# Last pair's softmax normalisation: reciprocals of the denominators moved to the value rows by DMA

A Trainium2 kernel in raw Bass, reviewed for correctness before it was run.

## The reference

~~~python
import numpy as np
import jax
import jax.numpy as jnp
def _softmax(x, axis=-1):
    return jax.nn.softmax(x, axis=axis)
def _gelu(x):
    return jax.nn.gelu(x, approximate=True)
def _silu(x):
    return jax.nn.silu(x)
def _sigmoid(x):
    return jax.nn.sigmoid(x)
def _layernorm(x, axis=-1, eps=1e-05):
    m = jnp.mean(x, axis=axis, keepdims=True)
    v = jnp.var(x, axis=axis, keepdims=True)
    return (x - m) / jnp.sqrt(v + eps)
def _scatter_add(tgt, idx, src, axis=0):
    return tgt.at[idx].add(src)
def _segment_sum(src, seg, n):
    return jax.ops.segment_sum(src, seg, n)
kernel_name = 'mk_prb_d1_jaxref_r2_d10c29'
def setup_inputs(seed: int=0):
    np.random.seed(seed)
    _w = jnp.asarray
    def _L0_attn_setup():
        import jax, jax.numpy as jnp
        import numpy as np
        B, S, D, H = (4, 1024, 512, 16)
        HD = D // H
        key = jax.random.key(seed)
        ks = jax.random.split(key, 5)
        s = 1.0 / np.sqrt(D)
        return {'x': jax.random.normal(ks[0], (B, S, D), dtype=jnp.float32), 'W_attn': jax.random.normal(ks[1], (D, 3 * D), dtype=jnp.float32) * s, 'b_attn': jnp.zeros((3 * D,), dtype=jnp.float32), 'W_proj': jax.random.normal(ks[2], (D, D), dtype=jnp.float32) * s, 'b_proj': jnp.zeros((D,), dtype=jnp.float32)}
    _L0_attn_in = _L0_attn_setup()
    def _L0_ffn_setup():
        import jax, jax.numpy as jnp
        import numpy as np
        BLOCK = 16
        _GRID = jnp.array([0.0, 0.5, 1.0, 1.5, 2.0, 3.0, 4.0, 6.0], dtype=jnp.float32)
        _MID = jnp.array([0.25, 0.75, 1.25, 1.75, 2.5, 3.5, 5.0], dtype=jnp.float32)
        def fp4_quant_dequant(x):
            shape = x.shape
            xb = x.reshape(shape[:-1] + (shape[-1] // BLOCK, BLOCK))
            scale = jnp.max(jnp.abs(xb), axis=-1, keepdims=True) / 6.0
            scale = jnp.maximum(scale, jnp.float32(1e-12))
            xn = xb / scale
            idx = jnp.searchsorted(_MID, jnp.abs(xn))
            q = _GRID[idx] * jnp.sign(xn) * scale
            return q.reshape(shape)
        def fp4_linear(x, w):
            xq = fp4_quant_dequant(x)
            wq = fp4_quant_dequant(w)
            return jnp.einsum('bsk,nk->bsn', xq, wq)
        key = jax.random.key(seed)
        k1, k2, k3, k4 = jax.random.split(key, 4)
        H, I = (512, 1408)
        x = jax.random.normal(k1, (4, 2048, H), dtype=jnp.float32)
        w_gate = jax.random.normal(k2, (I, H), dtype=jnp.float32) * 0.02
        w_up = jax.random.normal(k3, (I, H), dtype=jnp.float32) * 0.02
        w_down = jax.random.normal(k4, (H, I), dtype=jnp.float32) * 0.02
        return {'x': x, 'w_gate': w_gate, 'w_up': w_up, 'w_down': w_down}
    _L0_ffn_in = _L0_ffn_setup()
    _d = {'L0_attn_x': _L0_attn_in['x'], 'L0_attn_W_attn': _L0_attn_in['W_attn'], 'L0_attn_b_attn': _L0_attn_in['b_attn'], 'L0_attn_W_proj': _L0_attn_in['W_proj'], 'L0_attn_b_proj': _L0_attn_in['b_proj'], 'L0_ffn_w_gate': _L0_ffn_in['w_gate'], 'L0_ffn_w_up': _L0_ffn_in['w_up'], 'L0_ffn_w_down': _L0_ffn_in['w_down']}
    _x0 = _d['L0_attn_x']
    _d['L0_attn_x'] = jax.random.normal(jax.random.fold_in(jax.random.key(seed), 1), (8, 1024, 512), dtype=_x0.dtype)
    del _x0
    return _d
def reference(L0_attn_x, L0_attn_W_attn, L0_attn_b_attn, L0_attn_W_proj, L0_attn_b_proj, L0_ffn_w_gate, L0_ffn_w_up, L0_ffn_w_down):
    def _L0_attn_ref(x, W_attn, b_attn, W_proj, b_proj):
        import jax, jax.numpy as jnp
        import numpy as np
        B, S, D, H = (4, 1024, 512, 16)
        HD = D // H
        Bx, Sx, Dx = x.shape
        qkv = x @ W_attn + b_attn
        q, k, v = jnp.split(qkv, 3, axis=-1)
        q = q.reshape(Bx, Sx, H, HD).transpose(0, 2, 1, 3)
        k = k.reshape(Bx, Sx, H, HD).transpose(0, 2, 1, 3)
        v = v.reshape(Bx, Sx, H, HD).transpose(0, 2, 1, 3)
        att = jnp.einsum('bhqd,bhkd->bhqk', q, k) * HD ** (-0.5)
        causal = jnp.tril(jnp.ones((Sx, Sx), dtype=bool))
        att = jnp.where(causal[None, None], att, -jnp.inf)
        att = jax.nn.softmax(att, axis=-1)
        y = jnp.einsum('bhqk,bhkd->bhqd', att, v)
        y = y.transpose(0, 2, 1, 3).reshape(Bx, Sx, Dx)
        return y @ W_proj + b_proj
    def _L0_ffn_ref(x, w_gate, w_up, w_down):
        import jax, jax.numpy as jnp
        import numpy as np
        BLOCK = 16
        _GRID = jnp.array([0.0, 0.5, 1.0, 1.5, 2.0, 3.0, 4.0, 6.0], dtype=jnp.float32)
        _MID = jnp.array([0.25, 0.75, 1.25, 1.75, 2.5, 3.5, 5.0], dtype=jnp.float32)
        def fp4_quant_dequant(x):
            shape = x.shape
            xb = x.reshape(shape[:-1] + (shape[-1] // BLOCK, BLOCK))
            scale = jnp.max(jnp.abs(xb), axis=-1, keepdims=True) / 6.0
            scale = jnp.maximum(scale, jnp.float32(1e-12))
            xn = xb / scale
            idx = jnp.searchsorted(_MID, jnp.abs(xn))
            q = _GRID[idx] * jnp.sign(xn) * scale
            return q.reshape(shape)
        def fp4_linear(x, w):
            xq = fp4_quant_dequant(x)
            wq = fp4_quant_dequant(w)
            return jnp.einsum('bsk,nk->bsn', xq, wq)
        gate = fp4_linear(x, w_gate)
        y = fp4_linear(x, w_up)
        h = jax.nn.silu(gate) * y
        return fp4_linear(h, w_down)
    x = L0_attn_x
    xn = _layernorm(x, axis=-1)
    x = x + _L0_attn_ref(xn, L0_attn_W_attn, L0_attn_b_attn, L0_attn_W_proj, L0_attn_b_proj) + _L0_ffn_ref(xn, L0_ffn_w_gate, L0_ffn_w_up, L0_ffn_w_down)
    return x
_drawn_inputs = setup_inputs
def setup_inputs(seed=0):
    import zlib
    import numpy as np
    out = dict(_drawn_inputs(seed))
    spreads = {'L0_attn_b_attn': (0.0, 0.1), 'L0_attn_b_proj': (0.0, 0.1)}
    factors = {}
    for name, (base, spread) in spreads.items():
        noise = np.random.default_rng([zlib.crc32(name.encode()), seed]).standard_normal(out[name].shape)
        drawn = base * np.exp(spread * noise) if base else spread * noise
        out[name] = jnp.asarray(drawn.astype(out[name].dtype))
    for name, factor in factors.items():
        out[name] = (out[name] * factor).astype(out[name].dtype)
    return out
~~~

## The kernel before

This version passed the check below.

Parts that the change does not touch are left out, as marked.

~~~python
from contextlib import ExitStack
import concourse.bass as bass
from concourse import mybir
P = 128
ALU = mybir.AluOpType
ACT = mybir.ActivationFunctionType
AX = mybir.AxisListType
F32 = mybir.dt.float32
F32R = mybir.dt.float32r
BF16 = mybir.dt.bfloat16
HEADS = 16
EPS = 1e-5
MASKED = -1e30
BLK = 16
ROUND = float(2 ** 22)
TIE = 1.0 - 2.0 ** -24
MIN_SCALE = 1e-12
def attention(nc, x, w_attn, b_attn, w_proj, b_proj, qk_scratch, ones_scratch, inv_scratch, acc, norm_stats):
    B, S, D = x.shape
    HD = D // HEADS
    KC = D // P
    ST = S // P
    HG = P // HD
    G = HEADS // HG
    PAIRS = HEADS // 2
    HP = 2 * HD
    QC = 512
    NQ = S // QC
    PER = QC // P
    NQK = 2 * G * NQ
    SCALE = float(HD) ** -0.5
    KS = 3 * HD
    KM = KS + 2
    UNITS = [(c, kt, max(0, kt * P - c * QC)) for c in reversed(range(NQ)) for kt in range((c + 1) * PER)]
    NU = len(UNITS)
    ENDS = [i + 1 for i, (c, kt, _) in enumerate(UNITS) if kt == (c + 1) * PER - 1]
    ST_RING, PT_RING, SLOTS, XR = 3, 3, 4, 4
    TILES = 2 * ST
    TILE = [(h, q) for h in range(2) for t in range(ST // 2) for q in (ST - 1 - t, t)]
    SHARE = [2 if off == 0 else 1 if off < QC - P else 0 for _, _, off in UNITS]
    M_UNIT = ENDS[0] - 1
    EARLY = sum(SHARE[M_UNIT + 1:])
    INV_UNIT = 3
# ... lines 44 to 47 left out
    AHEAD = 2 * NQ
    QK = [(g, r, c) for c in range(NQ) for g in range(AHEAD // 2) for r in range(2)]
    QK += [(g, r, c) for g in range(AHEAD // 2, G) for r in range(2) for c in range(NQ)]
    GROUP0 = max(i for i, (g, _, _) in enumerate(QK) if g == 0) + 1
    OUT = [*range(ST // 2, ST), *range(ST // 2)]
    PROJ = """QK0 QK1 QK2 T4 QK3 T5 V0 T6 V1 T7 V2 QK4 QK5 V3 QK6 V4 QK7 V5
              QK8 QK9 QK10 QK11 QK12 QK13 QK14 QK15 V6 V7""".split()
    PROJ = [(use.rstrip("0123456789"), int(use.lstrip("TQKV"))) for use in PROJ]
    DENSE = PROJ + [("N", t) for t in range(XR)] + [("P", k) for k in range(ST)]
    DN = {use: i for i, use in enumerate(DENSE)}
    ND = len(DENSE)
    assert NQ == 2 and XR == PER and AHEAD == ST - XR and len(QK) == NQK and len(PROJ) == NQK + ST + ST - XR
    assert ND % 2 == 0 and XR % 2 == 0 and (PAIRS * NU * 2) % ST_RING == 0 and (PAIRS * NU) % PT_RING == 0
    with ExitStack() as ctx:
        def sb(name, shape, dt=F32):
            return ctx.enter_context(nc.sbuf_tensor(name, shape, dt))
        def sem(name):
            return ctx.enter_context(nc.semaphore(name))
# ... lines 66 to 74 left out
        stack01 = sb("stack01", [P, 2, 4, S], F32R)
        stage = sb("stage", [P, 2, 2, QC], F32R)
        v = sb("v", [P, ST * PAIRS * 3 * HD + HD])
        pt = sb("pt", [P, PT_RING, 2, QC])
        mx = sb("mx", [P, P])
        mr = sb("mr", [TILES, 2, P], F32R)
        yt = sb("yt", [P, G, S])
        ysum = sb("ysum", [P, NQ, QC])
        den = sb("den", [P, 2 * S // P])
        inv = sb("inv", [P, 2 * S // P])
        res = sb("res", [P, 2, D])
        ob = sb("ob", [P, 2, D])
        ident = sb("ident", [P, P])
        identb = sb("identb", [P, P], BF16)
# ... lines 89 to 92 left out
        ps_dense = ctx.enter_context(nc.psum_tensor("ps_dense", [P, 2, 512], F32))
        ps_s = ctx.enter_context(nc.psum_tensor("ps_s", [P, S], F32))
        ps_st = ctx.enter_context(nc.psum_tensor("ps_st", [P, ST_RING, 512], F32))
        ps_y = ctx.enter_context(nc.psum_tensor("ps_y", [P, QC], F32))
# ... lines 97 to 126 left out
        inv_out = sem("a_inv_out")
        inv_in = sem("a_inv_in")
        last_inverted = sem("a_last_inverted")
        y_div = sem("a_y_div")
        res_in = [sem(f"a_res_in{i}") for i in range(2)]
        o_res = sem("a_o_res")
        o_sum = sem("a_o_sum")
        o_out = [sem(f"a_o_out{i}") for i in range(2)]
        ONE = 1
        LOOPED = [*x_in, bn_part, bn_tile, var_eps, rstd, normed, kept, d_full, t_hi, t_lo, qk_hi, qk_lo, *qk_out,
                  v_done, *stack_in, s_full, s_max, m_full, m_hi, m_lo, m_in, st_full, st_exp, pv_done, y_copy, den_in, inverted,
                  last_inverted, inv_out, inv_in, y_div, *res_in, o_res, o_sum, *o_out]
        DMA = 16
        LOADS = 7
        LOADS_AFTER = {6: 4, 7: 3, 9: 1, 11: 1, 12: 1, 13: 1, 14: 1}
# ... lines 142 to 144 left out
        def stack(p):
            s = p % SLOTS
            return stack01[:, s] if s < 2 else arena[:, s - 2]
        def bank(kind, i):
            return ps_dense[:, DN[kind, i] % 2]
        def v_ones(t, p, h):
            first = (t * PAIRS + p) * 3 * HD + h * HP
            return v[:, first:first + HP]
        def y_rows(p, h):
            first = (p + h) % 2 * HP
            return (first, first + HD, first) if h == 0 else (first, first, first + HD)
        def over_heads():
            return stage[:, 0].rearrange("p a n -> p (a n)")
        def scores_bank(p, n):
            return ps_s[:, :] if p == 0 or n % 2 == 0 else ps_dense[:, 0]
        def y_bank(n):
            return ps_dense[:, 1] if n == 0 else ps_y[:, :]
        def filled(eng, b, kind, i, final=False):
            eng.wait_ge(d_full, b * ND + (ONE + XR + DN[kind, i] + 1 - (XR if final else 0)))
        X_BANK = [t % 2 if t < XR else DN["T", t] % 2 for t in range(ST)]
        HALVES = [(use, half) for use in PROJ for half in (0, 1)][-3 - TILES:-3]
        FIRST = {half: n for n, half in enumerate(HALVES)}
        NEEDS = {("QK", i): (c + 1) * PER for i, (_, _, c) in enumerate(QK)}
# ... lines 168 to 174 left out
        def _(sp):
            for k in range(KC):
                if k >= 2:
                    sp.wait_ge(w_lo, k - 1)
                sp.dma_start(w_stage(k), w_attn[k * P:(k + 1) * P, :]).then_inc(w_load[k % 2], DMA)
            rows = w_proj.rearrange("(k p) n -> p k n", p=P)
            sp.dma_start(wp[HD:P], rows[0:P - HD]).then_inc(b_load, DMA)
            sp.dma_start(wp[0:HD], rows[P - HD:P]).then_inc(b_load, DMA)
            sp.dma_start(bqk[:, :], b_attn[0:2 * D].rearrange("(g p) -> p g", p=P),
                         allow_slow_non_contiguous=True).then_inc(b_load, DMA)
# ... lines 185 to 188 left out
            sp.wait_ge(consts, 1)
            sp.dma_start(ones_scratch.rearrange("o (t n) -> (o t) n", n=HD), v[0:2 * S // HD, 0:HD]).then_inc(ones_out, DMA)
            sp.wait_ge(ones_out, DMA)
            def load_x(b, t):
# ... lines 193 to 196 left out
            def body(b, final):
                for t in range(XR, ST):
                    load_x(b, t)
                def stack_loads(p):
                    g, o = p * 2 // HG, p * 2 % HG * HD
                    loads = [(stack(p)[j * HD:(j + 1) * HD, 2 * r:2 * r + 2],
                              qk_scratch[r, part, g, o:o + HP].rearrange("(h d) n -> d h n", h=2))
                             for r, parts in ((0, (0, 1, 0)), (1, (0, 0, 1))) for j, part in enumerate(parts)]
# ... lines 205 to 217 left out
                for i, (g, r, c) in enumerate(QK):
                    sp.wait_ge(qk_lo, ONE + b * NQK + i + 1)
                    sp.dma_start(qk_scratch[r, :, g, :, c * QC:(c + 1) * QC].rearrange("l p n -> p l n"),
                                 stage[:, i % 2].bitcast(F32)).then_inc(qk_out[i % 2], DMA)
                    if i == GROUP0:
                        sent = sp.snap(ONE + b * (NQK // 2) * DMA + GROUP0 // 2 * DMA)
                        for h in range(2):
                            sp.wait_ge(qk_out[h], sent)
                    for _ in range(LOADS_AFTER.get(i, 0)):
                        load(*waiting.pop(0))
                sent = sp.snap(ONE + b * (NQK // 2) * DMA + (NQK // 2) * DMA)
                for h in range(2):
                    sp.wait_ge(qk_out[h], sent)
                for args in waiting:
                    load(*args)
                maxima(0)
                sp.wait_ge(v_done, ONE + b * ST + ST)
                for p in range(2, SLOTS):
                    for args in stack_loads(p):
                        load(*args)
                def invert(p):
                    sp.wait_ge(y_copy, ONE + b * PAIRS * NQ + (p + 1) * NQ)
                    for h in range(2):
                        for n in range(NQ):
                            first = (h * S + UNITS[ENDS[n] - 1][0] * QC) // den.shape[1]
                            sp.dma_start(den[first:first + QC // den.shape[1], :],
                                         ysum[y_rows(p, h)[2]:y_rows(p, h)[2] + 1, n].rearrange("o (a k) -> o a k", k=den.shape[1]))\
                              .then_inc(den_in, DMA)
                    sp.wait_ge(inverted, ONE + b * (PAIRS - 1) + p + 1)
                    sp.dma_start(inv_scratch.rearrange("h (a k) -> (h a) k", k=den.shape[1]), inv[:, :]).then_inc(inv_out, DMA)
                    sp.wait_ge(inv_out, ONE + b * (PAIRS - 1) * DMA + (p + 1) * DMA)
                    for h in range(2):
                        sp.dma_start(over_heads()[y_rows(p, h)[1]:y_rows(p, h)[1] + HD].bitcast(F32),
                                     inv_scratch[h:h + 1, :].to_broadcast([HD, S])).then_inc(inv_in, DMA)
                for p in range(PAIRS):
                    if p:
                        invert(p - 1)
                    if p + 1 < PAIRS:
                        maxima(p + 1)
                    if p + SLOTS < PAIRS:
                        sp.wait_ge(st_exp, ONE + b * PAIRS * NU * 2 + (p + 1) * NU * 2)
                        for args in stack_loads(p + SLOTS):
                            load(*args)
                    if p + 2 == PAIRS and not final:
                        for t in range(XR):
                            load_x(b + 1, t)
            batches(sp, body)
        @block.gpsimd
        def _(pool):
            pool.memset(ident[:, :], 0.0)
            pool.memset(identb[:, :], 0.0)
            pool.memset(causal[:, :], 0.0)
            pool.memset(mx[:, :], 0.0).then_inc(zeroed, 1)
            pool.memset(eps[:, :], EPS)
            pool.memset(mhalf[:, :], -0.5)
            pool.memset(v[:, :], 1.0).then_inc(consts, 1)
            pool.wait_ge(zeroed, 1)
            for m in (ident, identb):
                pool.affine_select(out=m[:, :], in_=m[:, :], compare_op=ALU.not_equal, fill=1.0,
                                   base=0, pattern=[[-1, P]], channel_multiplier=1)
            pool.affine_select(out=causal[:, :], in_=causal[:, :], compare_op=ALU.is_ge, fill=MASKED,
                               base=0, pattern=[[-1, P]], channel_multiplier=1).then_inc(consts, 1)
            pool.wait_ge(consts, 2)
            pool.wait_ge(b_load, 5 * DMA)
            def inv_std(b, t):
                pool.wait_ge(bn_tile, ONE + b * ST + t + 1)
                nc.gpsimd.tensor_tensor(mv[:, t, 1:2], mv[:, t, 1:2], eps[:, :], ALU.add).then_inc(var_eps, 1)
                pool.wait_ge(var_eps, ONE + b * ST + t + 1)
                nc.gpsimd.tensor_tensor(mv[:, t, 1:2], mv[:, t, 1:2], mhalf[:, :], ALU.pow).then_inc(rstd, 1)
            for t in range(XR):
                inv_std(0, t)
            def body(b, final):
                for t in range(XR, ST):
                    inv_std(b, t)
                def x_and_bias(t):
                    pool.wait_ge(res_in[t % 2], ONE + b * (ST // 2) * DMA + (t // 2 + 1) * DMA)
                    nc.gpsimd.tensor_tensor(res[:, t % 2], res[:, t % 2], bp[:, :], ALU.add).then_inc(o_res, 1)
                for t in range(2):
                    x_and_bias(t)
                pool.wait_ge(o_res, ONE + b * ST + 2)
                for p in range(PAIRS):
                    direct = p == PAIRS - 1
                    if not direct:
                        pool.wait_ge(inv_in, ONE + b * (PAIRS - 1) * 2 * DMA + (p + 1) * 2 * DMA)
                    for n in range(NQ):
                        c = UNITS[ENDS[n] - 1][0]
                        cols = slice(c * QC, (c + 1) * QC)
                        for h in range(2):
                            if direct:
                                pool.wait_ge(last_inverted, ONE + b * NQ * 2 + n * 2 + h + 1)
                            rows = slice(y_rows(p, h)[1], y_rows(p, h)[1] + HD)
                            by = ob[rows, n] if direct else over_heads()[rows, cols].bitcast(F32)
                            nc.gpsimd.tensor_tensor(yt[rows, p * 2 // HG, cols], ysum[rows, n], by,
                                                    ALU.mult).then_inc(y_div, 1)
                    if p == PAIRS - 3 and not final:
                        pool.wait_ge(y_div, ONE + b * PAIRS * NQ * 2 + (p + 1) * NQ * 2)
                        for t in range(XR):
                            inv_std(b + 1, t)
                        pool.wait_ge(rstd, ONE + (b + 1) * ST + XR)
                pool.wait_ge(y_div, ONE + b * PAIRS * NQ * 2 + PAIRS * NQ * 2)
                for t in range(2, ST):
                    x_and_bias(t)
            batches(pool, body)
        @block.vector
        def _(dve):
            for k in range(KC):
                dve.wait_ge(w_hi, k + 1)
                nc.vector.tensor_tensor(wa[:, 1, k], w_stage(k), wa[:, 0, k].bitcast(F32), ALU.subtract).then_inc(w_lo, 1)
            dve.wait_ge(b_load, 5 * DMA)
            dve.wait_ge(consts, 2)
            def stats(b, t):
                dve.wait_ge(x_in[t % XR], ONE + b * (ST // XR) * DMA + (t // XR + 1) * DMA)
                nc.vector.bn_stats(st6[:, t % 2], xs[:, t % XR]).then_inc(bn_part, 1)
                if t == 0:
                    dve.wait_ge(kept, ONE + b)
                dve.wait_ge(bn_part, ONE + b * ST + t + 1)
                nc.vector.memset(carrier[:, :], 0.0)
                nc.vector.bn_aggr(mv[:, t], st6[:, t % 2]).then_inc(bn_tile, 1)
            def norm(b, t):
                dve.wait_ge(rstd, ONE + b * ST + t + 1)
                nc.vector.tensor_scalar(xs[:, t % XR], xs[:, t % XR], mv[:, t, 0:1], mv[:, t, 1:2],
                                        ALU.subtract, ALU.mult).then_inc(normed, 1)
            def low_of_x(b, t):
                dve.wait_ge(t_hi, ONE + b * ST + t + 1)
                cols = slice(t * P, (t + 1) * P)
                nc.vector.tensor_tensor(arena[:, 1, :, cols], ps_dense[:, X_BANK[t]].rearrange("p (k n) -> p k n", k=KC),
                                        arena[:, 0, :, cols].bitcast(F32), ALU.subtract).then_inc(t_lo, 1)
            for t in range(XR):
                stats(0, t)
            for t in range(XR):
                norm(0, t)
            for t in range(XR):
                low_of_x(0, t)
            def body(b, final):
                def row_max(p, n):
                    h, q = TILE[n]
                    dve.wait_ge(s_full, ONE + b * PAIRS * TILES + p * TILES + n + 1)
                    nc.vector.tensor_reduce(mx[:, h * ST + q:h * ST + q + 1], scores_bank(p, n)[:, 0:(q + 1) * P], axis=AX.X,
                                            op=ALU.max, negate=True).then_inc(s_max, 1)
                def split_max(p):
                    dve.wait_ge(m_full, ONE + b * PAIRS + p + 1)
                    dve.wait_ge(m_in, ONE + b * PAIRS * 2 * DMA + p * 2 * DMA)
                    nc.vector.tensor_copy(mr[:, 0], ps_s[0:TILES, 0:P]).then_inc(m_hi, 1)
                    dve.wait_ge(m_hi, ONE + b * PAIRS + p + 1)
                    nc.vector.tensor_tensor(mr[:, 1], ps_s[0:TILES, 0:P], mr[:, 0].bitcast(F32),
                                            ALU.subtract).then_inc(m_lo, 1)
                def leave(p, n):
                    dve.wait_ge(y_div, ONE + b * PAIRS * NQ * 2 + max((p - 1) * NQ * 2 + (n + 1) * 2, 0))
                    dve.wait_ge(pv_done, ONE + b * PAIRS * NU + p * NU + ENDS[n])
                    nc.vector.tensor_copy(ysum[:, n], y_bank(n)).then_inc(y_copy, 1)
                def invert_last(n):
                    dve.wait_ge(o_out[n], ONE + b * (ST // 2) * DMA)
                    dve.wait_ge(y_copy, ONE + b * PAIRS * NQ + (PAIRS - 1) * NQ + n + 1)
                    for h in range(2):
                        _, o, d = y_rows(PAIRS - 1, h)
                        nc.vector.reciprocal(ob[o:o + HD, n], ysum[d:d + HD, n]).then_inc(last_inverted, 1)
                def invert(p):
                    dve.wait_ge(den_in, ONE + b * (PAIRS - 1) * 2 * NQ * DMA + (p + 1) * 2 * NQ * DMA)
                    nc.vector.reciprocal(inv[:, :], den[:, :]).then_inc(inverted, 1)
                def add(k):
                    if k >= 2:
                        dve.wait_ge(o_out[k % 2], ONE + b * (ST // 2) * DMA + (k // 2) * DMA)
                    if k == 1:
                        dve.wait_ge(y_div, ONE + b * PAIRS * NQ * 2 + PAIRS * NQ * 2)
                    dve.wait_ge(o_res, ONE + b * ST + k + 1)
                    filled(dve, b, "P", k, final)
                    nc.vector.tensor_tensor(ob[:, k % 2], bank("P", k), res[:, k % 2], ALU.add).then_inc(o_sum, 1)
                def low_of_qk(i):
                    g, r, c = QK[i]
                    dve.wait_ge(qk_hi, ONE + b * NQK + i + 1)
                    nc.vector.scalar_tensor_tensor(out=stage[:, i % 2, 1], in0=bank("QK", i),
                                                   scalar=bqk[:, r * G + g:r * G + g + 1],
                                                   in1=stage[:, i % 2, 0].bitcast(F32), op0=ALU.add,
                                                   op1=ALU.subtract).then_inc(qk_lo, 1)
                def v_of(t):
                    filled(dve, b, "V", t)
                    dst = v[:, t * PAIRS * 3 * HD:(t + 1) * PAIRS * 3 * HD].rearrange("p (a n) -> p a n", a=PAIRS)
                    nc.vector.tensor_tensor(dst[:, :, HD:3 * HD], bank("V", t).rearrange("p (a n) -> p a n", a=PAIRS),
                                            bv[:, :].rearrange("p (a n) -> p a n", a=PAIRS), ALU.add).then_inc(v_done, 1)
                def keep():
                    dve.wait_ge(rstd, ONE + b * ST + ST)
                    nc.vector.tensor_copy(norm_stats[:, bass.ds(b * ST, ST), :], mv[:, :, :]).then_inc(kept, 1)
                aside = {("QK", 0): [(stats, b, 4)], ("QK", 1): [(norm, b, 4), (stats, b, 5)],
                         ("QK", 2): [(norm, b, 5), (stats, b, 6)], ("QK", 3): [(norm, b, 6), (stats, b, 7)],
                         ("V", 0): [(norm, b, 7), (keep,)]}
                for use in PROJ:
                    kind, i = use
                    if (use, 0) in FIRST:
                        row_max(0, FIRST[use, 0])
                    {"T": lambda t: low_of_x(b, t), "QK": low_of_qk, "V": v_of}[kind](i)
                    if (use, 1) in FIRST:
                        row_max(0, FIRST[use, 1])
                    for step, *args in aside.get(use, []):
                        step(*args)
                    if use == PROJ[-2]:
                        split_max(0)
                for n in range(EARLY):
                    row_max(1, n)
                for p in range(PAIRS):
                    for u in range(NU):
                        tiles = beside(p, u)
                        for n in tiles[:1]:
                            row_max(*n)
                        if u in ENDS:
                            leave(p, ENDS.index(u))
                            if p == PAIRS - 1:
                                invert_last(0)
                        if u == 0 and p:
                            leave(p - 1, NQ - 1)
                        for n in tiles[1:]:
                            row_max(*n)
                        if u == M_UNIT and p + 1 < PAIRS:
                            split_max(p + 1)
                        if u == INV_UNIT and p:
                            invert(p - 1)
                        if p == PAIRS - 1 and not final:
                            if u < XR:
                                stats(b + 1, u)
                            if u in (5, 6):
                                for t in range(XR // 2):
                                    norm(b + 1, u % 5 * XR // 2 + t)
                leave(PAIRS - 1, NQ - 1)
                if not final:
                    for t in range(XR):
                        low_of_x(b + 1, t)
# ... lines 443 to 447 left out
        def _(act):
# ... lines 449 to 459 left out
            def body(b, final):
# ... lines 461 to 477 left out
                for w in range(PAIRS * NU):
                    off = UNITS[w % NU][2]
                    act.wait_ge(pv_done, ONE + b * PAIRS * NU + max(w - PT_RING + 1, 0))
                    for h in range(2):
                        act.wait_ge(st_full, ONE + b * PAIRS * NU * 2 + 2 * w + h + 1)
                        nc.scalar.activation(pt[:, w % PT_RING, h, 0:QC - off],
                                             ps_st[:, (2 * w + h) % ST_RING, 0:QC - off], ACT.Exp,
                                             scale=SCALE).then_inc(st_exp, 1)
                if not final:
                    for t in range(XR):
                        filled(act, b, "N", t)
                        high_of_x(t)
                for k, t in enumerate(OUT):
                    act.wait_ge(o_sum, ONE + b * ST + k + 1)
                    act.dma_start(acc[b, t * P:(t + 1) * P, :], ob[:, k % 2]).then_inc(o_out[k % 2], DMA)
                    if k + 2 < ST:
                        load(k + 2)
# ... lines 495 to 498 left out
        def _(pe):
# ... lines 500 to 512 left out
            def body(b, final):
                def emptied(kind, i):
                    n = DN[kind, i] - 2
                    if n < 0:
                        pe.wait_ge(o_sum, ONE + b * ST)
                        return
                    k, j = DENSE[n - (XR if final and kind == "P" and i < 2 else 0)]
                    if k == "N":
                        pe.wait_ge(t_lo, ONE + (b + 1) * ST + j + 1)
# ... lines 522 to 533 left out
                def scores(p, n):
# ... lines 535 to 537 left out
                    if n == 0:
                        pe.wait_ge(stack_in[p % SLOTS], ONE + b * (PAIRS // SLOTS) * LOADS * DMA
                                   + (p // SLOTS + 1) * LOADS * DMA)
                        pe.wait_ge(m_lo, ONE + b * PAIRS + p)
                    pe.wait_ge(s_max, ONE + b * PAIRS * TILES + p * TILES + max(n - 1, 0) if p else
                               ONE + b * PAIRS * TILES + n)
                    qs = stack(p)[0:KS, h, q * P:(q + 1) * P]
# ... lines 545 to 553 left out
                def transposed_scores(p, u):
                    c, kt, off = UNITS[u]
                    for h in range(2):
                        w = (p * NU + u) * 2 + h
                        pe.wait_ge(st_exp, ONE + b * PAIRS * NU * 2 + max(w - ST_RING + 1, 0))
                        out = ps_st[:, w % ST_RING, 0:QC - off]
                        diagonal = kt >= c * PER
                        last = nc.tensor.matmul(out, stack(p)[0:KM, 2 + h, kt * P:(kt + 1) * P],
                                                stack(p)[0:KM, h, c * QC + off:(c + 1) * QC], start=True,
                                                stop=not diagonal)
                        if diagonal:
                            last = nc.tensor.matmul(out[:, 0:P], causal[:, :], identb[:, :], start=False, stop=True)
                        last.then_inc(st_full, 1)
                def times_v(p, u):
                    c, kt, off = UNITS[u]
                    n = 0 if u < ENDS[0] else 1
                    if kt == 0:
                        pe.wait_ge(y_copy, ONE + b * PAIRS * NQ + max(p * NQ + n - 1, 0))
                    w = p * NU + u
                    pe.wait_ge(st_exp, ONE + b * PAIRS * NU * 2 + 2 * w + 2)
                    for h in range(2):
                        row = y_rows(p, h)[0]
                        last = nc.tensor.matmul(y_bank(n)[row:row + HP, off:QC], v_ones(kt, p, h),
                                                pt[:, w % PT_RING, h, 0:QC - off], start=kt == 0,
                                                stop=kt == (c + 1) * PER - 1)
                    last.then_inc(pv_done, 1)
                split = 0
                for use in PROJ:
# ... lines 582 to 590 left out
                    if kind == "QK":
                        g, r, c = QK[i]
                        split_product(use, lambda l, k: wa[:, l, k, r * D + g * P:r * D + (g + 1) * P],
                                      lambda l, k: arena[:, l, k, c * QC:(c + 1) * QC])
                    else:
                        split_product(use, lambda l, k: arena[:, l, k, i * P:(i + 1) * P],
                                      lambda l, k: wa[:, l, k, 2 * D:3 * D])
# ... lines 598 to 616 left out
                times_v(PAIRS - 1, NU - 1)
                if not final:
                    for t in range(XR):
                        emptied("N", t)
                        if t == 1:
                            pe.wait_ge(y_copy, ONE + b * PAIRS * NQ + (PAIRS - 1) * NQ + 1)
                        transpose_x(b + 1, t)
                for k, t in enumerate(OUT):
                    emptied("P", k)
                    if k % PER == 0:
                        pe.wait_ge(y_div, ONE + b * PAIRS * NQ * 2 + (PAIRS - 1) * NQ * 2 + (k // PER + 1) * 2)
                    for g in range(G):
                        last = nc.tensor.matmul(bank("P", k), yt[:, g, t * P:(t + 1) * P], wp[:, g, :],
                                                start=g == 0, stop=g == G - 1)
                    last.then_inc(d_full, 1)
            batches(pe, body)
def feed_forward(nc, x, w_gate, w_up, w_down, acc, norm_stats, out):
    N, D = x.shape
    F = w_gate.shape[0]
    KC, FC = D // P, F // P
    NT = N // P
    CH = [(f, min(512, F - f)) for f in range(0, F, 512)]
    DR = D // P
    TR = [(f, min(8, FC - f)) for f in range(0, FC, 8)]
    assert len(CH) == 3 and len(TR) == 2
    X_AT = FC * 3 * 2 // 3
    DMA = 16
    ONE = 1
    with ExitStack() as ctx:
        def sb(name, shape, dt=F32):
            return ctx.enter_context(nc.sbuf_tensor(name, shape, dt))
        def sem(name):
            return ctx.enter_context(nc.semaphore(name))
# ... lines 650 to 667 left out
        ps = ctx.enter_context(nc.psum_tensor("f_ps", [P, 3, 2, 512], F32))
        ps_o = ctx.enter_context(nc.psum_tensor("f_ps_o", [P, D], F32))
# ... lines 670 to 692 left out
        LINKS = 5
        def quantise(chain, base, src, t, d, a, sc, scaled, absed, abs_value, done):
# ... lines 695 to 699 left out
            link(nc.vector.tensor_reduce(sc[:, 0], blocks(src), axis=AX.X, op=ALU.max, apply_absolute_value=True))
            link(nc.vector.tensor_scalar(sc[:, 1], sc[:, 0], 1.0 / 6.0, MIN_SCALE, ALU.mult, ALU.max))
            link(nc.vector.reciprocal(sc[:, 2], sc[:, 1]))
            link(nc.vector.tensor_scalar(sc[:, 2], sc[:, 2], TIE, None, ALU.mult))
            nc.vector.tensor_tensor(blocks(t), blocks(src), wide(sc[:, 2]), ALU.mult).then_inc(scaled, 1)
            nc.vector.wait_ge(absed, abs_value)
            link(nc.vector.scalar_tensor_tensor(out=d, in0=a, scalar=1.5 * ROUND, in1=t, op0=ALU.max, op1=ALU.add))
            nc.vector.scalar_tensor_tensor(out=d, in0=a, scalar=1.5 * ROUND, in1=d, op0=ALU.max,
                                           op1=ALU.subtract).then_inc(done[0], 1)
            nc.vector.wait_ge(done[0], done[1])
            nc.vector.tensor_tensor(blocks(t), blocks(d), wide(sc[:, 1]), ALU.mult).then_inc(done[2], 1)
        x_d, h_d, w_d = sem("f_x_d"), sem("f_h_d"), sem("f_w_d")
        block = ctx.enter_context(nc.Block())
        def parts(cols):
            return [(f, min(4, cols // P - f)) for f in range(0, cols // P, 4)]
        GU_PARTS, D_PARTS = len(parts(D)), len(parts(F))
        @block.sync
        def _(sp):
# ... lines 718 to 747 left out
            sp.wait_ge(o_out, NT * DMA)
        @block.gpsimd
        def _(pool):
            pool.memset(ident[:, :], 0.0).then_inc(zeroed, 1)
            pool.wait_ge(zeroed, 1)
            pool.affine_select(out=ident[:, :], in_=ident[:, :], compare_op=ALU.not_equal, fill=1.0,
                               base=0, pattern=[[-1, P]], channel_multiplier=1).then_inc(consts, 1)
        def out_of(w_gu, j, f, n):
# ... lines 756 to 765 left out
        def _(dve):
            def one(w, j, first, some, tile):
                cols = D if w < 2 else F
                dve.wait_ge(w_in, tile * DMA + DMA)
                quantise(w_chain, tile * LINKS, h[:, 0:cols], ht[:, 0:cols], hd[:, 0:cols], ha[:, 0:cols],
                         hs[:, :, 0:cols // BLK], w_t, w_abs, tile + 1, (w_d, tile + 1, w_q))
                for n, (f, k) in enumerate(some):
                    dst = out_of(w, j, f, k)
# ... lines 774 to 777 left out
            def quantise_x(t):
                dve.wait_ge(x_in, t * DMA + DMA)
                if not isinstance(t, int) or t:
                    dve.wait_ge(xt_lo, t)
                nc.vector.tensor_scalar(xd[:, :], xt[:, :], norm_stats[:, bass.ds(t, 1), 0], norm_stats[:, bass.ds(t, 1), 1],
                                        ALU.subtract, ALU.mult).then_inc(x_n, 1)
                dve.wait_ge(x_n, t + 1)
                quantise(x_chain, t * LINKS, xd[:, :], xq[:, :], xd[:, :], xa[:, :], xsc, x_t, x_abs, t + 1,
# ... lines 786 to 790 left out
            def times_up(t, c):
                f, n = CH[c]
                dve.wait_ge(s_done, t * 3 + c + 1)
                nc.vector.tensor_tensor(h[:, f:f + n], silu[:, c, 0:n], ps[:, [0, 1, 1][c], 1, 0:n],
                                        ALU.mult).then_inc(h_mul, 1)
            def low_of_h(t, n):
                f, k = TR[n]
# ... lines 798 to 805 left out
            def add(t):
                dve.wait_ge(a_in, t * DMA + DMA)
                dve.wait_ge(o_full, t + 1)
                if not isinstance(t, int) or t:
                    dve.wait_ge(o_out, t * DMA)
                nc.vector.tensor_tensor(ot[:, :], ps_o[:, :], at[:, :], ALU.add).then_inc(o_add, 1)
            def step(t, first=False, second=False, last=False):
                if not first:
                    quantise_h(t - 1)
                times_up(t, 0)
                times_up(t, 1)
                if not first and not second:
                    add(t - 2)
                if not first:
                    low_of_h(t - 1, 0)
                    low_of_h(t - 1, 1)
# ... lines 822 to 839 left out
        def _(act):
            def one(w, j, first, some, tile):
                cols = D if w < 2 else F
                act.wait_ge(w_t, ONE + tile + 1)
                nc.scalar.activation(ha[:, 0:cols], ht[:, 0:cols], ACT.Abs, scale=ROUND).then_inc(w_abs, 1)
                for n, (f, k) in enumerate(some):
                    act.wait_ge(w_full, first + n + 1)
# ... lines 847 to 962 left out
def layer(nc, x, w_attn, b_attn, w_proj, b_proj, w_gate, w_up, w_down, out):
    B, S, D = x.shape
    groups = D // P
    with ExitStack() as ctx:
        qk_scratch = nc.dram_tensor("qk_scratch", (2, 2, groups, P, S), F32).ap()
        ones_scratch = nc.dram_tensor("ones_scratch", (2, S), F32).ap()
        inv_scratch = nc.dram_tensor("inv_scratch", (2, S), F32).ap()
        acc = nc.dram_tensor("acc_scratch", (B, S, D), F32).ap()
        norm_stats = ctx.enter_context(nc.sbuf_tensor("norm_stats", [P, B * S // P, 2], F32))
# ... lines 972 to 974 left out
_INS = ["L0_attn_x", "L0_attn_W_attn", "L0_attn_b_attn", "L0_attn_W_proj", "L0_attn_b_proj",
        "L0_ffn_w_gate", "L0_ffn_w_up", "L0_ffn_w_down"]
def kernel(**inputs):
# ... lines 978 to 983 left out
    for name in _INS:
        a = _np.ascontiguousarray(inputs[name])
        arrays[f"in_{name}"] = a
        args.append(nc.dram_tensor(f"in_{name}", a.shape, _mybir.dt.from_np(a.dtype), kind="ExternalInput").ap())
    shape = tuple(inputs["L0_attn_x"].shape)
    args.append(nc.dram_tensor("out_0", shape, _mybir.dt.float32, kind="ExternalOutput").ap())
# ... lines 990 to 993 left out
~~~

## The change

For the last pair of heads the reciprocals of the softmax denominators no longer come from two 32-row VectorE instructions per half that write into other partitions. One 128-row `reciprocal` per half now fills `ob[:, n]`. The sync queue then copies the two denominator blocks into the matching value rows of `over_heads()`. GpSimd can therefore use one multiply for every pair, gated by `inv_in`, and VectorE issues fewer instructions at the end of a batch.

~~~diff
--- before.py
+++ after.py
@@ -260,8 +260,15 @@
                             load(*args)
                     if p + 2 == PAIRS and not final:
                         for t in range(XR):
                             load_x(b + 1, t)
+                for n in range(NQ):
+                    sp.wait_ge(last_inverted, ONE + b * NQ + n + 1)
+                    c = UNITS[ENDS[n] - 1][0]
+                    for h in range(2):
+                        _, o, d = y_rows(PAIRS - 1, h)
+                        sp.dma_start(over_heads()[o:o + HD, c * QC:(c + 1) * QC].bitcast(F32), ob[d:d + HD, n])\
+                          .then_inc(inv_in, DMA)
             batches(sp, body)
         @block.gpsimd
         def _(pool):
             pool.memset(ident[:, :], 0.0)
@@ -295,21 +302,17 @@
                 for t in range(2):
                     x_and_bias(t)
                 pool.wait_ge(o_res, ONE + b * ST + 2)
                 for p in range(PAIRS):
-                    direct = p == PAIRS - 1
-                    if not direct:
-                        pool.wait_ge(inv_in, ONE + b * (PAIRS - 1) * 2 * DMA + (p + 1) * 2 * DMA)
                     for n in range(NQ):
                         c = UNITS[ENDS[n] - 1][0]
                         cols = slice(c * QC, (c + 1) * QC)
+                        if n == 0 or p == PAIRS - 1:
+                            pool.wait_ge(inv_in, ONE + b * (PAIRS + NQ - 1) * 2 * DMA + (p + n + 1) * 2 * DMA)
                         for h in range(2):
-                            if direct:
-                                pool.wait_ge(last_inverted, ONE + b * NQ * 2 + n * 2 + h + 1)
                             rows = slice(y_rows(p, h)[1], y_rows(p, h)[1] + HD)
-                            by = ob[rows, n] if direct else over_heads()[rows, cols].bitcast(F32)
-                            nc.gpsimd.tensor_tensor(yt[rows, p * 2 // HG, cols], ysum[rows, n], by,
-                                                    ALU.mult).then_inc(y_div, 1)
+                            nc.gpsimd.tensor_tensor(yt[rows, p * 2 // HG, cols], ysum[rows, n],
+                                                    over_heads()[rows, cols].bitcast(F32), ALU.mult).then_inc(y_div, 1)
                     if p == PAIRS - 3 and not final:
                         pool.wait_ge(y_div, ONE + b * PAIRS * NQ * 2 + (p + 1) * NQ * 2)
                         for t in range(XR):
                             inv_std(b + 1, t)
@@ -367,11 +370,9 @@
                     nc.vector.tensor_copy(ysum[:, n], y_bank(n)).then_inc(y_copy, 1)
                 def invert_last(n):
                     dve.wait_ge(o_out[n], ONE + b * (ST // 2) * DMA)
                     dve.wait_ge(y_copy, ONE + b * PAIRS * NQ + (PAIRS - 1) * NQ + n + 1)
-                    for h in range(2):
-                        _, o, d = y_rows(PAIRS - 1, h)
-                        nc.vector.reciprocal(ob[o:o + HD, n], ysum[d:d + HD, n]).then_inc(last_inverted, 1)
+                    nc.vector.reciprocal(ob[:, n], ysum[:, n]).then_inc(last_inverted, 1)
                 def invert(p):
                     dve.wait_ge(den_in, ONE + b * (PAIRS - 1) * 2 * NQ * DMA + (p + 1) * 2 * NQ * DMA)
                     nc.vector.reciprocal(inv[:, :], den[:, :]).then_inc(inverted, 1)
                 def add(k):
~~~

## The check

The check is the build for the chip, then a run in the instruction-level simulator with its race detector on. The run must end, and the outputs must be finite and agree with the reference within bounds. The ways it can end:

A. it passes
B. a data race: two accesses to the same memory (SBUF, PSUM or DRAM) that nothing orders, a PSUM bank conflict among them
C. a semaphore race: a wait that different increments can meet, or an increment or clear that is not ordered with a wait and can change what the wait sees
D. deadlock or hang: instructions wait on each other for ever, whether the build finds the cycle, the simulator stops, or the run times out
E. NaN or inf turns up in an output or on the way
F. wrong values: finite, but they differ from the reference by more than the check allows
G. a read of memory that was never written or still holds another tile's data, or an access out of bounds
H. the build refuses the kernel: no space, an operand or instruction that the hardware rules do not allow, or a check of the builder such as low-precision accumulation
I. the chip stops the program with an error

## The review, before the run

Constants: PAIRS = 8, NQ = 2, NU = 12, ENDS = [8, 12], DMA = 16. For pair 7, `y_rows` gives value rows 96–127 and denominators 64–95 for h = 0. For h = 1 it gives values 0–31 and denominators 32–63.

**Totals.**
- `inv_in` gains 7·2 + 2·2 = 18 DMAs per batch, which is 288 and equals `(PAIRS + NQ - 1) * 2 * DMA`. Pool waits for 32(p+1) at n = 0, and for 256 and 288 on the last pair.
- `last_inverted` now rises by NQ per batch and sync waits for `ONE + b * NQ + n + 1`. Both totals agree.

**`inv_in` on the last pair (least trusted).** Two groups of DMAs share this semaphore, and the wait for the first group is a partial count.
- Sync issues the two n = 0 copies and waits only for `last_inverted` n = 1. It then issues the two n = 1 copies on the same `inv_in`.
- Pool's n = 0 wait is base + 256. Pairs 0–6 supply 224, so it needs 32 more, and the four copies together can supply 64.
- For the wait to mean "n = 0 has landed", the n = 1 copies must be ordered after it or after the landing of both n = 0 copies. They are issued after `invert_last(1)`, which needs `y_copy` of `leave(7, 1)`.
- That `leave` waits for `y_div` at (p-1)·4 + 4 = 28, which is only pair 6 complete. Its `pv_done` wait concerns PE alone.
- The visible `low_of_x(b + 1, t)` steps wait for `t_hi`, and nothing shown ties them to pair 7's `y_div`. The call of `invert_last(1)` is in omitted lines. If it precedes `add(0)`, as expected, no edge runs from Pool's n = 0 wait to the n = 1 copies.
- One n = 0 copy plus one n = 1 copy can therefore satisfy the wait. The Trainium skill's page "DMA: Bandwidth & Descriptors" says completion is not FIFO per issuing engine and asks for one semaphore per in-flight slot.
- Consequences: Pool could read stale `over_heads()` columns 512–1023. The early `y_div` could also release P0 and let `add(0)` overwrite `ob[:, 0]` while a copy still reads it.
- In practice four units of work separate the groups, so values would likely be right in a timed run. The race detector is what should object.
- Elsewhere the kernel splits such semaphores: `x_in`, `qk_out`, `res_in` and `o_out` are lists per slot.
- Earlier pairs are safe. `invert(p)`, or for pair 7 `invert_last(0)`, needs `y_copy` of pair p, and `leave` chains that to the previous pair's `y_div` and its `inv_in` wait.

**`over_heads()` / `stage[:, 0]`.** Pair 7 writes rows 0–31 and 96–127, which pair 5 used last. `leave(7, 0)` waits for `y_div` 26, which is past pair 5. Pair 6 uses rows 32–95, so it is disjoint. In the next batch the ScalarE write follows all `o_sum`. These depend on P4 and so on the full `y_div`. Safe.

**`ob`.** `invert_last` keeps `dve.wait_ge(o_out[n], ...)`. `add(1)` waits for the full `y_div`, hence for `inv_in` 288, so half 1 is safe. Half 0 rests on the doubtful wait.

**`ysum`.** `leave` copies all 128 rows. The two `times_v` blocks cover rows 0–63 and 64–127, and kt = 0 has off = 0, so every column is written. No uninitialised read.

**Deadlock.** Sync issues `invert(6)` and the next x loads before the new waits. `last_inverted` n = 0 comes at u = 8, after DVE's `invert(6)` at u = 3. It depends on nothing that sync issues later. No cycle.

**Numerics.** The reciprocal now also covers value rows. An inf needs a y that is zero or deeply subnormal, which is very unlikely, and those rows are never read. The denominators and the multiply are unchanged.

**Shapes and dtypes.** Each copy is [32, 512] fp32 to a fp32 bitcast, with partitions in dim 0. All legal. Pool's inputs share a start partition.

Chances: A 0.20, B 0.08, C 0.66, D 0.02, E 0.01, F 0.01, G 0.01, H 0.01, I 0.00.

Forecast: C.

## The result

The version failed with a semaphore race.

~~~text
SemaphoreRace: SP (I-508) increments semaphore 143:a_inv_in from 257 to 273 and is not ordered after Pool (I-896)'s wait for it >= 257, which can be met by SP (I-503) (incremented it to 241), SP (I-504) (incremented it to 257) and also by SP (I-504) (incremented it to 257) and this update: on hardware the wait may pass after either.
~~~

## The repair

A later version passed the same check. Against the failing version:

~~~diff
--- before.py
+++ after.py
@@ -121,27 +121,28 @@
         st_full = sem("a_st_full")
         st_exp = sem("a_st_exp")
         pv_done = sem("a_pv_done")
         y_copy = sem("a_y_copy")
         den_in = sem("a_den_in")
         inverted = sem("a_inverted")
         inv_out = sem("a_inv_out")
         inv_in = sem("a_inv_in")
         last_inverted = sem("a_last_inverted")
+        last_in = [sem(f"a_last_in{n}") for n in range(NQ)]
         y_div = sem("a_y_div")
         res_in = [sem(f"a_res_in{i}") for i in range(2)]
         o_res = sem("a_o_res")
         o_sum = sem("a_o_sum")
         o_out = [sem(f"a_o_out{i}") for i in range(2)]
         ONE = 1
         LOOPED = [*x_in, bn_part, bn_tile, var_eps, rstd, normed, kept, d_full, t_hi, t_lo, qk_hi, qk_lo, *qk_out,
                   v_done, *stack_in, s_full, s_max, m_full, m_hi, m_lo, m_in, st_full, st_exp, pv_done, y_copy, den_in, inverted,
-                  last_inverted, inv_out, inv_in, y_div, *res_in, o_res, o_sum, *o_out]
+                  last_inverted, *last_in, inv_out, inv_in, y_div, *res_in, o_res, o_sum, *o_out]
         DMA = 16
         LOADS = 7
         LOADS_AFTER = {6: 4, 7: 3, 9: 1, 11: 1, 12: 1, 13: 1, 14: 1}
         flat_pt = pt[:, :, :, :].rearrange("p r h n -> p (r h n)")
         def w_stage(k):
             return flat_pt[:, (k % 2) * 3 * D:(k % 2 + 1) * 3 * D]
         def stack(p):
             s = p % SLOTS
             return stack01[:, s] if s < 2 else arena[:, s - 2]
@@ -261,19 +262,19 @@
                     if p + 2 == PAIRS and not final:
                         for t in range(XR):
                             load_x(b + 1, t)
                 for n in range(NQ):
                     sp.wait_ge(last_inverted, ONE + b * NQ + n + 1)
                     c = UNITS[ENDS[n] - 1][0]
                     for h in range(2):
                         _, o, d = y_rows(PAIRS - 1, h)
                         sp.dma_start(over_heads()[o:o + HD, c * QC:(c + 1) * QC].bitcast(F32), ob[d:d + HD, n])\
-                          .then_inc(inv_in, DMA)
+                          .then_inc(last_in[n], DMA)
             batches(sp, body)
         @block.gpsimd
         def _(pool):
             pool.memset(ident[:, :], 0.0)
             pool.memset(identb[:, :], 0.0)
             pool.memset(causal[:, :], 0.0)
             pool.memset(mx[:, :], 0.0).then_inc(zeroed, 1)
             pool.memset(eps[:, :], EPS)
             pool.memset(mhalf[:, :], -0.5)
@@ -300,20 +301,22 @@
                     pool.wait_ge(res_in[t % 2], ONE + b * (ST // 2) * DMA + (t // 2 + 1) * DMA)
                     nc.gpsimd.tensor_tensor(res[:, t % 2], res[:, t % 2], bp[:, :], ALU.add).then_inc(o_res, 1)
                 for t in range(2):
                     x_and_bias(t)
                 pool.wait_ge(o_res, ONE + b * ST + 2)
                 for p in range(PAIRS):
                     for n in range(NQ):
                         c = UNITS[ENDS[n] - 1][0]
                         cols = slice(c * QC, (c + 1) * QC)
-                        if n == 0 or p == PAIRS - 1:
-                            pool.wait_ge(inv_in, ONE + b * (PAIRS + NQ - 1) * 2 * DMA + (p + n + 1) * 2 * DMA)
+                        if p == PAIRS - 1:
+                            pool.wait_ge(last_in[n], ONE + b * 2 * DMA + 2 * DMA)
+                        elif n == 0:
+                            pool.wait_ge(inv_in, ONE + b * (PAIRS - 1) * 2 * DMA + (p + 1) * 2 * DMA)
                         for h in range(2):
                             rows = slice(y_rows(p, h)[1], y_rows(p, h)[1] + HD)
                             nc.gpsimd.tensor_tensor(yt[rows, p * 2 // HG, cols], ysum[rows, n],
                                                     over_heads()[rows, cols].bitcast(F32), ALU.mult).then_inc(y_div, 1)
                     if p == PAIRS - 3 and not final:
                         pool.wait_ge(y_div, ONE + b * PAIRS * NQ * 2 + (p + 1) * NQ * 2)
                         for t in range(XR):
                             inv_std(b + 1, t)
                         pool.wait_ge(rstd, ONE + (b + 1) * ST + XR)
~~~

## Which parts matter

Each of these was run through the same check:

- only the part of the repair at lines 130 to 130 (from `y_div = sem("a_y_div")`) of the failing version: failed with a semaphore race, as before
- the repair without its part at lines 138 to 138 (from `last_inverted, inv_out, inv_in, y_div, *res_in, o_res, o_sum, *o_out]`) of the failing version: deadlocked ("DeadlockException: Deadlock detected! / simulate(): machine quiescent with 45 timeline(s) still parked — deadlock: /   core 0 I-176: parked on SemWait { wait: SyncWait { sync_type: semaphore, id: 122, ant_name: Some("a_qk_lo"), wait_mode: sem_ge_reg, wait_value: None, wait_reg: Some("SP_tmp_173") }, receive_overhead_ns: 0 }")
- the repair without its part at lines 270 to 270 (from `.then_inc(inv_in, DMA)`) of the failing version: deadlocked ("DeadlockException: Deadlock detected! / simulate(): machine quiescent with 45 timeline(s) still parked — deadlock: /   core 0 I-178: parked on SemWait { wait: SyncWait { sync_type: semaphore, id: 122, ant_name: Some("a_qk_lo"), wait_mode: sem_ge_reg, wait_value: None, wait_reg: Some("SP_tmp_175") }, receive_overhead_ns: 0 }")
- the repair without its part at lines 309 to 310 (from `if n == 0 or p == PAIRS - 1:`) of the failing version: deadlocked ("DeadlockException: Deadlock detected! / simulate(): machine quiescent with 43 timeline(s) still parked — deadlock: /   core 0 I-178: parked on SemWait { wait: SyncWait { sync_type: semaphore, id: 122, ant_name: Some("a_qk_lo"), wait_mode: sem_ge_reg, wait_value: None, wait_reg: Some("SP_tmp_175") }, receive_overhead_ns: 0 }")

## Why

**The fault.** One semaphore counts two groups of DMAs, and the wait for the first group is not ordered before the second group. The copies added on the sync queue all end in `.then_inc(inv_in, DMA)`, for n = 0 and n = 1 alike. GpSimd gates the last pair with `pool.wait_ge(inv_in, ONE + b * (PAIRS + NQ - 1) * 2 * DMA + (p + n + 1) * 2 * DMA)`.

**The arithmetic.** PAIRS is 8, NQ is 2, `ONE` is 1 and `DMA` is 16. With b = 0, pairs 0 to 6 add two DMAs each and bring `inv_in` to 1 + 7·32 = 225. For p = 7 and n = 0 the wait is for 1 + 8·32 = 257.
- The two n = 0 copies take the count from 225 to 241 and then to 257. These are I-503 and I-504 in the message.
- The first n = 1 copy is I-508, which takes it from 257 to 273.
- I-504 and I-508 also add 32. So 257 can be reached while I-503 is still in flight, which is the second combination that the message names.

**Why nothing orders I-508 after the wait.** Between the n = 0 and the n = 1 copies, sync waits only for `last_inverted`, which `invert_last(1)` raises after `y_copy` of `leave(7, 1)`. That `leave` waits for `y_div` at (7-1)·4 + 4 = 28, which completes pair 6 and no part of pair 7. Its other wait is on `pv_done`, from TensorE. Neither reaches GpSimd's n = 0 wait of pair 7. The place where `invert_last(1)` is called is not visible, but the message confirms that no order exists.

Earlier pairs escape because `invert(p + 1)` on sync, or for pair 6 the `invert_last(0)` that the n = 0 copies wait for, needs `y_copy` of pair p + 1. `leave(p + 1, ·)` waits for `y_div` increments of pair p, which come after pair p's `inv_in` wait. The last pair has two groups inside one pair, while `leave` looks one pair back.

The version before was safe here. It counted `last_inverted` from VectorE instructions, and no DMA took part.

**The repair.** `last_in` gives each half its own semaphore. The copies use `.then_inc(last_in[n], DMA)`, and the last pair waits with `pool.wait_ge(last_in[n], ONE + b * 2 * DMA + 2 * DMA)`. Only two DMAs per batch raise each semaphore, so the wait needs both. This cures the race: an n = 1 copy can no longer fill the count of n = 0. The factor in the `inv_in` wait returns to `PAIRS - 1`, because only 14 DMAs per batch now raise it.

**What the partial runs show.**
- The declaration alone fails with the same race, so it cures nothing by itself. It only supplies the name for the other parts.
- Without the change to the increments, the kernel deadlocks: GpSimd waits on `last_in`, which no DMA raises.
- Without the change to the waits, it deadlocks: GpSimd waits for 257 on `inv_in`, which stops at 225 in the first batch.
- Without the `LOOPED` entry it deadlocks too. The likely reason is that `LOOPED` members start at `ONE`. Two copies then give 32, and the wait asks for 33. The code that uses `LOOPED` is not visible, so this is an inference. It agrees with `inv_in` standing at 225 rather than 224.

In these deadlocks the printed entry is a wait on `a_qk_lo`. Only sync waits on that semaphore in the visible code. It is probably sync, gone on to the next batch's `QK` loop behind the stalled GpSimd. The other parked entries are not printed.

**Not settled.** No run shows whether wrong data was ever read.

## On a chip

The wait could pass early on a chip: the Trainium skill's page "DMA: Bandwidth & Descriptors" says that two DMAs in flight on one semaphore can fill each other's count, with stale reads observed on trn2. GpSimd could then multiply by old `over_heads()` values. By the code, the `ysum` copies that the two groups' reciprocals wait for are four units of work apart, so an n = 0 copy that is issued or lands late would be needed; no chip run is shown.

## The review in hindsight

The forecast was right in letter and in cause. The deciding step was to ask what orders the n = 1 copies after GpSimd's n = 0 wait, and to follow `last_inverted` back through `leave(7, 1)` to `y_div` at 28, "which is only pair 6 complete".

The review's "One n = 0 copy plus one n = 1 copy can therefore satisfy the wait" is the very combination the message names, and its 224 plus 32 matches 225 to 257 once `ONE` is added. It also saw that the batch totals agree, and did not let that close the question. Its remark that other semaphores of the kernel are lists per slot is the form the repair took.

One link rested on a call in lines that are left out, and the review said so. The further harm it listed, a stale read and an early overwrite of `ob[:, 0]`, is not shown by the run.

## What to carry to other kernels

When a change adds DMAs to an existing semaphore, matching totals are not enough. For each wait below the final count, list every increment that may be issued before the wait has passed, and check that no set of them that can have landed without all of the counted ones reaches the value, parts of a DMA's increment included, since its engines count up separately. If a later DMA can be issued without passing through the waiter and before all of the counted DMAs are known to have landed, give each group its own semaphore. Then move increments, waits, the remaining counts and any list that initialises semaphores together: here, leaving out any one of the increments, the waits or the list entry deadlocked.
